# A change to a kernel

A Trainium2 kernel in raw Bass. Each change is traced through the code before it is run; then its result is given, and at the end why.

## The inputs

From the reference program:

~~~python
kernel_name = 'mk_decoder_postln_d1_seqx_r8_0e14db'
~~~

The reference program's inputs, by name, type and shape:

~~~text
x: float32 [32, 56, 128]
ctx_1024: float32 [32, 1500, 128]
L0_attn_w_attn: float32 [128, 384]
L0_attn_b_attn: float32 [384]
L0_attn_w_proj: float32 [128, 128]
L0_attn_b_proj: float32 [128]
L0_xattn_wq: float32 [128, 128]
L0_xattn_wk: float32 [128, 128]
L0_xattn_wv: float32 [128, 128]
L0_xattn_wo: float32 [128, 128]
L0_xattn_rel_bias: float32 [32, 16]
L0_ffn_w1_w: float32 [512, 128]
L0_ffn_w1_s: float32 [512]
L0_ffn_w2_w: float32 [512, 128]
L0_ffn_w2_s: float32 [512]
L0_ffn_h1_w: float32 [512, 512]
L0_ffn_h1_s: float32 [512]
L0_ffn_h2_w: float32 [512, 512]
L0_ffn_h2_s: float32 [512]
L0_ffn_w3_w: float32 [128, 512]
L0_ffn_w3_s: float32 [128]
~~~

## The kernel

This version passes the check below. Parts that the changes do not touch are left out, as marked.

~~~python
from contextlib import ExitStack
import numpy as np
import concourse.bass as bass
from concourse import mybir
F32 = mybir.dt.float32
BF16 = mybir.dt.bfloat16
ALU = mybir.AluOpType
ACT = mybir.ActivationFunctionType
AX = mybir.AxisListType
B, T, C, S = 32, 56, 128, 1500
H, DH = 16, 8
HID = 512
P = 128
EPS = 1e-5
TOK = B * T
GB = 8
NG = B // GB
GT = GB * T
TT = 2 * T
NTG = GT // TT
PAIRS = H // 2
SLOTS = 6
KRUNS = (3, 2, 1)
QPART = (0, 0, 0, 1, 1, 2)
ROWS = 2 * SLOTS * DH
C_ROW = ROWS
M_ROW = ROWS + 3
AUG = ROWS + 6
HT = H * T
HALF = HT // 2
ST = -(-S // P)
CH = 500
NCH = S // CH
RING = 3
BODY = 6
TRIPS = 4
NEAR = 146
URANGE = NEAR + T - 1
VG = 6
A_COLS, B_COLS = 3 * T, 2 * T
PIECES = 5
MASKED = -10000000000.0
LOWEST = -3.0e38
def st_rows(j):
    return min(P, S - j * P)
class Shared:
    pass
def stack_k(sp, d, m, u, signal):
    r = u % RING
    for a in range(2):
        row = a * SLOTS * DH
        for parts in KRUNS:
# ... lines 53 to 58 stand in the diff
        sb = lambda n, sh, dt=F32: ctx.enter_context(nc.sbuf_tensor(n, sh, dt))
        xt = m.xh[:, 0, :]
        qt, kt, at, qrest = (m.xh[:, i, :].rearrange("p (g n) -> p g n", g=NG) for i in (1, 2, 3, 4))
        res = m.x1[:, :, :].rearrange("p (g i) c -> p g i c", g=NG)
        wqkv, wproj, wq = sb("wqkv", [C, 3 * C]), sb("wproj", [C, C]), sb("wq", [C, C])
        bqk, bv, bproj, mask = sb("bqk", [C, 2]), sb("bv", [T, C]), sb("bproj", [TT, C]), sb("mask", [T, T])
        v = sb("v", [T, NG, GB, C])
        sc = sb("sc", [T, NG, GB, T])
        x1t = qt
        pt = at[0:T, :, :]
        smx, ssum, srec = sb("smx", [T, NG, GB]), sb("ssum", [T, NG, GB]), sb("srec", [T, NG, GB])
        stats, mv = sb("stats", [TT, NG, NTG, 6]), sb("mv", [TT, NG, NTG, 2])
        sd, rstd = sb("sd", [TT, NG, NTG]), sb("rstd", [TT, NG, NTG])
        qpart = sb("qpart", [C, 3, TOK], BF16)
        eps = sb("eps", [TT, 1])
# ... lines 74 to 80 stand in the diff
        ps = ctx.enter_context(nc.psum_tensor("sa_ps", [P, 8, 512], F32))
        s_ld, s_xn = sem("ld"), sem("xn")
        s_q, s_k, s_v, s_qe, s_ke, s_ve = (sem(n) for n in ("q", "k", "v", "qe", "ke", "ve"))
# ... lines 84 to 98 stand in the diff
            sp.dma_start(rel[:, :], d["rel_bias"]).then_inc(s_ur, 16)
            sp.dma_start(onehot[:, :], d["onehot"]).then_inc(s_ur, 16)
            sp.dma_start(wk[:, :], d["wk"]).then_inc(s_wk, 16)
            sp.dma_start(ctxt[0], d["ctxT"][0:C, :]).then_inc(s_cx[0], 16)
            for dst, src in ((wqkv, d["w_attn"]), (bqk, d["b_qk"]), (wproj, d["w_proj"]),
                             (wq, d["wq"]), (mask, d["mask"])):
                sp.dma_start(dst[:, :], src).then_inc(s_ld, 16)
            sp.dma_start(xt, d["xT"]).then_inc(s_ld, 16)
            sp.dma_start(bv[:, :], d["b_v"].broadcast_to([T, C])).then_inc(s_ld, 16)
            sp.dma_start(bproj[:, :], d["b_proj"].broadcast_to([TT, C])).then_inc(s_ld, 16)
            sp.dma_start(m.ident[:, :], d["ident"]).then_inc(s_ld, 16)
            sp.dma_start(m.x1[:, :, :], d["x"].rearrange("(i p) c -> p i c", p=TT)).then_inc(s_xn, 16)
            sp.dma_start(far[:, :], d["rel_bias"][31:32, :]).then_inc(s_far, 16)
            sp.wait_ge(s_ue, 1)
# ... lines 113 to 120 stand in the diff
                             c_parts[:, :, :]).then_inc(s_kz, 16)
            sp.wait_ge(s_ud, 16)
            skewed = d["skew"].rearrange("(p a) t u -> a p (t u)", a=2)
# ... lines 124 to 126 left out
            for n in range(RING):
# ... lines 128 to 132 left out
                sp.wait_ge(s_kw, 48 * (n + 1))
                stack_k(sp, d, m, n, s_kl)
            for g in range(NG):
# ... lines 136 to 143 stand in the diff
        def _(pool):
            nc.gpsimd.memset(m.qst[:, :, :, :], 0.0).then_inc(s_mem, 1)
            nc.gpsimd.memset(ones[:, :], 1.0).then_inc(s_mem, 1)
            nc.gpsimd.memset(eps[:, :], EPS).then_inc(s_xb, 1)
            for n in range(RING):
# ... lines 149 to 154 left out
                if n == 0:
                    pool.wait_ge(s_ld, NLD)
                    pool.wait_ge(s_xn, 16)
                    nc.gpsimd.tensor_tensor(m.x1[:, :, :], m.x1[:, :, :],
                                            bproj[:, :].unsqueeze(1).broadcast_to([TT, NG * NTG, C]),
                                            ALU.add).then_inc(s_xb, 1)
                    pool.wait_ge(s_xb, 2)
            pool.wait_ge(s_kr, 3 * RING)
            nc.gpsimd.memset(m.vals[:, :, :, :], 1.0).then_inc(s_mem, 1)
        @block.tensor
        def _(pe):
# ... lines 166 to 174 stand in the diff
                    for c in range(NCH):
                        if 3 * n + c >= 2:
# ... lines 177 to 186 stand in the diff
                        pe.wait_ge(s_nte, 2 * i)
                    for p in range(4):
                        cols = slice(p * TT, (p + 1) * TT)
                        nc.tensor.transpose(ps[:, 2, cols], m.near_nat[:, 4 * i + p, 0:P], m.ident[0:TT, 0:TT])
                        mm = nc.tensor.transpose(ps[0:NEAR - P, 3, cols], m.near_nat[:, 4 * i + p, P:NEAR],
                                                 m.ident[0:TT, 0:TT])
                    mm.then_inc(s_nt, 1)
                if st == 0:
# ... lines 195 to 198 left out
                    xg = xt[:, g * GT:(g + 1) * GT]
                    nc.tensor.matmul(ps[:, 0, 0:GT], wqkv[:, 0:C], xg, start=True, stop=True).then_inc(s_q, 1)
                    nc.tensor.matmul(ps[:, 1, 0:GT], wqkv[:, C:2 * C], xg, start=True, stop=True).then_inc(s_k, 1)
                    for b in range(GB):
                        mm = nc.tensor.matmul(ps[0:T, 2 + b // 4, (b % 4) * C:(b % 4 + 1) * C],
                                              xt[:, g * GT + b * T:g * GT + (b + 1) * T], wqkv[:, 2 * C:3 * C],
                                              start=True, stop=True)
                    mm.then_inc(s_v, 1)
                if st == 1:
# ... lines 208 to 211 left out
                    for b in range(GB):
                        mm = nc.tensor.matmul(ps[0:T, 4, b * T:(b + 1) * T], qt[:, g, b * T:(b + 1) * T],
                                              kt[:, g, b * T:(b + 1) * T], start=True, stop=True)
                    mm.then_inc(s_s, 1)
                if st == 2:
# ... lines 217 to 221 left out
                    for b in range(GB):
                        mm = nc.tensor.transpose(ps[0:T, 5, b * T:(b + 1) * T], sc[:, g, b, :], m.ident[0:T, 0:T])
                    mm.then_inc(s_pt, 1)
                if st == 3:
# ... lines 226 to 231 left out
                    for b in range(GB):
                        mm = nc.tensor.matmul(ps[:, 6, b * T:(b + 1) * T], v[:, g, b, :],
                                              pt[:, g, b * T:(b + 1) * T], start=True, stop=True)
                    mm.then_inc(s_o, 1)
                if st == 4:
                    pe.wait_ge(s_oe, g + 1)
                    if g:
                        pe.wait_ge(s_ye, g)
                    for i in range(NTG):
                        mm = nc.tensor.matmul(ps[0:TT, 7, i * C:(i + 1) * C], at[:, g, i * TT:(i + 1) * TT],
                                              wproj[:, :], start=True, stop=True)
                    mm.then_inc(s_y, 1)
                if st == 5:
# ... lines 245 to 248 left out
                    for i in range(NTG):
                        mm = nc.tensor.transpose(ps[:, 5, i * TT:(i + 1) * TT], m.x1[:, g * NTG + i, :],
                                                 m.ident[0:TT, 0:TT])
                    mm.then_inc(s_x1t, 1)
                if st == 6:
                    pe.wait_ge(s_x1e, g + 1)
                    pe.wait_ge(s_sm, NG)
                    if g:
                        pe.wait_ge(s_qr, g)
# ... lines 258 to 266 stand in the diff
                    for c in range(NCH):
                        act.wait_ge(s_kp, 3 * n + c + 1)
# ... lines 269 to 275 stand in the diff
                    nc.scalar.activation(qt[:, g, :], ps[:, 0, 0:GT], ACT.Identity, bias=bqk[:, 0:1]).then_inc(s_qe, 1)
                if st == 1:
                    act.wait_ge(s_sub, g + 1)
                    nc.scalar.activation(sc[:, g, :, :], sc[:, g, :, :], ACT.Exp).then_inc(s_e, 1)
                if st == 3:
                    act.wait_ge(s_o, g + 1)
                    nc.scalar.copy(at[:, g, :], ps[:, 6, 0:GT]).then_inc(s_oe, 1)
                if st == 4:
                    act.wait_ge(s_var, g + 1)
                    act.wait_ge(s_xb, 1)
                    nc.scalar.activation(sd[:, g, :], mv[:, g, :, 1], ACT.Sqrt, bias=eps[:, 0:1]).then_inc(s_sd, 1)
                if st == 5:
                    act.wait_ge(s_x1t, g + 1)
                    nc.scalar.copy(x1t[:, g, :], ps[:, 5, 0:GT]).then_inc(s_x1e, 1)
                if st == 6:
                    act.wait_ge(s_qx, g + 1)
                    nc.scalar.copy(qpart[:, 0, g * GT:(g + 1) * GT], ps[:, 4, 0:GT]).then_inc(s_q1, 1)
        @block.vector
        def _(dve):
            count = [0]
            def link(ins):
                count[0] += 1
                ins.then_inc(s_ch, 1)
                dve.wait_ge(s_ch, count[0])
# ... lines 300 to 307 stand in the diff
                    nc.vector.tensor_tensor(far_left[:, :], far[:, :], far_part[:, 0, :], ALU.subtract).then_inc(s_fp, 1)
                    dve.wait_ge(s_fp, 2)
                    nc.vector.tensor_copy(far_part[:, 1, :], far_left[:, :]).then_inc(s_fp, 1)
                    dve.wait_ge(s_fp, 3)
                    nc.vector.tensor_tensor(far_part[:, 2, :], far_left[:, :], far_part[:, 1, :],
                                            ALU.subtract).then_inc(s_fd, 1)
                    dve.wait_ge(s_fd, 1)
# ... lines 315 to 326 stand in the diff
                    dve.wait_ge(s_k, g + 1)
                    nc.vector.tensor_scalar(kt[:, g, :], ps[:, 1, 0:GT], bqk[:, 1:2], None, ALU.add).then_inc(s_ke, 1)
                    dve.wait_ge(s_v, g + 1)
                    nc.vector.tensor_tensor(v[:, g, :, :], ps[0:T, 2:4, :].rearrange("p a (b c) -> p (a b) c", b=4),
                                            bv[:, :].unsqueeze(1).broadcast_to([T, GB, C]), ALU.add).then_inc(s_ve, 1)
                if st == 1:
                    dve.wait_ge(s_s, g + 1)
                    nc.vector.scalar_tensor_tensor(
                        out=scg, in0=ps[0:T, 4, 0:GT].rearrange("p (b s) -> p b s", b=GB), scalar=float(C) ** -0.5,
                        in1=mask[:, :].unsqueeze(1).broadcast_to([T, GB, T]), op0=ALU.mult, op1=ALU.add).then_inc(s_sm, 1)
                    dve.wait_ge(s_sm, g + 1)
                    link(nc.vector.tensor_reduce(smx[:, g, :], scg, AX.X, ALU.max))
                    nc.vector.tensor_tensor(scg, scg, bc(smx), ALU.subtract).then_inc(s_sub, 1)
                if st == 2:
                    dve.wait_ge(s_e, g + 1)
# ... lines 342 to 347 stand in the diff
                    dve.wait_ge(s_y, g + 1)
                    dve.wait_ge(s_xb, 2)
                    nc.vector.tensor_tensor(res[:, g, :, :].rearrange("p i c -> p (i c)"), ps[0:TT, 7, :],
                                            res[:, g, :, :].rearrange("p i c -> p (i c)"),
                                            ALU.add).then_inc(s_ye, 1)
                    dve.wait_ge(s_ye, g + 1)
                    for i in range(NTG):
                        ins = nc.vector.bn_stats(stats[:, g, i, :], res[:, g, i, :])
                    link(ins)
# ... lines 357 to 362 stand in the diff
                        ins = nc.vector.tensor_scalar(m.x1[:, g * NTG + i, :], res[:, g, i, :], mv[:, g, i, 0:1],
                                                      rstd[:, g, i:i + 1], ALU.subtract, ALU.mult)
                    ins.then_inc(s_x1, 1)
                if st == 6:
                    q = lambda i: qpart[:, i, g * GT:(g + 1) * GT]
                    dve.wait_ge(s_q1, g + 1)
                    nc.vector.tensor_tensor(qrest[:, g, :], ps[:, 4, 0:GT], q(0), ALU.subtract).then_inc(s_qr, 1)
                    dve.wait_ge(s_qr, g + 1)
                    link(nc.vector.tensor_copy(q(1), qrest[:, g, :]))
                    nc.vector.tensor_tensor(q(2), qrest[:, g, :], q(1), ALU.subtract).then_inc(s_q3, 1)
def cross_attention_block(nc, d, m):
    with ExitStack() as ctx:
        sem = lambda n: ctx.enter_context(nc.semaphore("ca_" + n))
        sb = lambda n, sh, dt=F32: ctx.enter_context(nc.sbuf_tensor(n, sh, dt))
        wk, wv = sb("wk", [C, C]), sb("wv", [C, C])
        sel = sb("sel", [P, 2, P])
        ctxt = sb("ctxt", [C, RING, S])
        k_left, kpart = sb("k_left", [C, S]), sb("kpart", [C, 3, S], BF16)
        e_sb = sb("e_sb", [P, RING, HT])
        near_out = sb("near_out", [TT, 2, NEAR])
        cmax, nmax = sb("cmax", [TT, 2, 1 + NCH, PAIRS]), sb("nmax", [TT, PAIRS])
        nmp, nm_left = sb("nmp", [PAIRS, 3, TT], BF16), sb("nm_left", [PAIRS, TT])
        x_sb, den, rec = sb("x_sb", [P, PIECES * T]), sb("den", [P, PIECES * T]), sb("rec", [P, PIECES * T])
        max_ps = ctx.enter_context(nc.psum_tensor("max_ps", [P, 2, 512], F32))
        st_ps = ctx.enter_context(nc.psum_tensor("st_ps", [P, 2, 2, 512], F32))
        pv_ps = ctx.enter_context(nc.psum_tensor("pv_ps", [P, 512], F32))
        misc = ctx.enter_context(nc.psum_tensor("misc", [P, 512], F32))
        s_w = sem("w")
        s_ctx = [sem(f"ctx{r}") for r in range(RING)]
        s_kw, s_q = [sem(f"kw{i}") for i in range(3)], [sem(f"q{r}") for r in range(RING)]
        s_kl = [sem(f"kl{r}") for r in range(RING)]
        s_md = [sem(f"md{r}") for r in range(2)]
        s_mx, s_st, s_kp, s_vp, s_nt, s_pv, s_dn = (sem(n) for n in ("mx", "st", "kp", "vp", "nt", "pv", "dn"))
        s_k1, s_kf, s_k2, s_ve, s_ex, s_xr, s_nr, s_dr = (
            sem(n) for n in ("k1", "kf", "k2", "ve", "ex", "xr", "nr", "dr"))
        s_kr, s_k3, s_np = sem("kr"), sem("k3"), sem("np")
        s_mr, s_nb, s_nm, s_rc, s_xh = (sem(n) for n in ("mr", "nb", "nm", "rc", "xh"))
        block = ctx.enter_context(nc.Block())
# ... lines 401 to 412 left out
        def filled(g, n, ring, step):
            return BODY // ring * step * g + step * (n // ring + 1)
        def later(g, n):
            return not isinstance(g, int) or RING <= n < B
        def wait(eng, s, v):
            if not isinstance(v, int) or v > 0:
                eng.wait_ge(s, v)
        def live(g, n):
            return not isinstance(g, int) or 0 <= n < B
        FIRST = -2
        M0 = 6
        CHUNKS = PAIRS * NCH
# ... lines 425 to 427 left out
        def max_items(g, u, j):
            for i in range(2):
                lag, n = (1, 2 * (j + ST - M0) + i) if j < M0 else (2, 2 * (j - M0) + i)
                if live(g, u + lag):
                    yield lag, n, n // PAIRS, n % PAIRS
        def misc_user(g, u, j):
            user = MISC.get(j)
            return user if user and (later if user[0] == "k" else live)(g, u + user[2]) else None
        def misc_free(pe, g, u, j):
            for back in range(1, 4 * ST):
                uu, jj = u + (j - back) // ST, (j - back) % ST
                user = misc_user(g, uu, jj)
                if user:
                    kind, part, lag = user
                    n = batch(g, uu + lag)
                    if kind == "k":
                        pe.wait_ge(s_kf, 3 * (n - RING) + part + 1)
                    elif kind == "v":
                        pe.wait_ge(s_ve, 3 * n + part + 1)
                    else:
                        pe.wait_ge(s_dr if kind == "den" else s_nr, n + 1)
# ... lines 449 to 455 stand in the diff
                wait(pe, s_ex, batch(g, u) * ST + j - 1)
                K = st_rows(j)
                for p in range(PAIRS):
                    mm = nc.tensor.matmul(st_ps[0:K, j % 2, p // 4, (p % 4) * TT:(p % 4 + 1) * TT],
                                          m.kst[0:AUG, u % RING, p, j * P:j * P + K],
                                          m.qst[0:AUG, u % RING, p, :],
                                          start=True, stop=True)
                mm.then_inc(s_st, 1)
            def max_chunk(g, u, item):
# ... lines 465 to 472 stand in the diff
                                 m.kst[0:M_ROW, r, p, c * CH:(c + 1) * CH],
                                 start=True, stop=True).then_inc(s_mx, 1)
            def values_a(g, u, j):
                n = batch(g, u)
                wait(pe, s_ex, n * ST + j + 1)
# ... lines 478 to 480 left out
                K = st_rows(j)
                for q in range(4):
                    nc.tensor.matmul(pv_ps[32 * q:32 * q + 32, 0:A_COLS],
                                     m.vals[0:K, u % 2, j, 32 * q:32 * q + 32],
                                     e_sb[0:K, j % RING, q * A_COLS:(q + 1) * A_COLS],
                                     start=(j == 0), stop=(j == ST - 1), skip_group_check=True)
            def values_b(g, u, j):
                K = st_rows(j)
                for i in range(2):
                    q = i + 2 * (j % 2)
                    off = 4 * A_COLS + i * B_COLS
                    mm = nc.tensor.matmul(pv_ps[32 * q:32 * q + 32, A_COLS:A_COLS + B_COLS],
                                          m.vals[0:K, u % 2, j, 32 * (4 + i):32 * (5 + i)],
                                          e_sb[0:K, j % RING, off:off + B_COLS],
                                          start=False, stop=(j >= ST - 2), skip_group_check=True)
                mm.then_inc(s_pv, 1)
            def iteration(g, u):
                for j in range(ST):
                    if live(g, u):
# ... lines 500 to 503 left out
                    pv = (g, u - 1, ST - 2 + j) if j < 2 else (g, u, j - 2)
                    if live(g, pv[1]):
# ... lines 506 to 508 left out
                    if live(g, pv[1]):
                        values_b(*pv)
                    user = misc_user(g, u, j)
# ... lines 512 to 517 stand in the diff
                        if part == 0:
                            pe.wait_ge(s_ctx[r], filled(g, u + lag, RING, 16))
                        nc.tensor.matmul(misc[:, 0:CH], wk[:, :], ctxt[:, r, part * CH:(part + 1) * CH],
                                         start=True, stop=True).then_inc(s_kp, 1)
                    if kind == "v":
                        for i in range(4):
                            t = 4 * part + i
                            mm = nc.tensor.matmul(misc[0:st_rows(t), i * C:(i + 1) * C],
                                                  ctxt[:, r, t * P:t * P + st_rows(t)], wv[:, :],
                                                  start=True, stop=True)
                        mm.then_inc(s_vp, 1)
                    if kind == "den":
# ... lines 530 to 533 left out
                    if kind == "nmt":
                        pe.wait_ge(s_nm, n + 1)
                        nc.tensor.transpose(misc[0:PAIRS, 0:TT], nmax[:, :], m.ident[0:TT, 0:TT]).then_inc(s_nt, 1)
            run(iteration)(pe)
        @block.vector
        def _(dve):
            def iteration(g, u):
                b = batch(g, u)
                for j in range(ST):
                    if j < 2 and live(g, u):
                        dve.wait_ge(s_st, b * ST + j + 1)
                        if j == 0:
                            t, near = st_ps[:, 0, :, 0:HALF], m.near_t0[:, :].rearrange("p (a c) -> p a c", a=2)
                        else:
                            t = st_ps[0:NEAR - P, 1, :, 0:HALF].rearrange("p a (h t) -> p a h t", t=T)
                            t = t[:, :, :, T - NEAR + P:T]
                            near = m.near_t1[:, :].rearrange("p (a h t) -> p a h t", a=2, t=T)
                            near = near[:, :, :, T - NEAR + P:T]
                        nc.vector.tensor_tensor(t, t, near, ALU.add).then_inc(s_nb, 1)
                    for lag, n, c, p in max_items(g, u, j):
                        dve.wait_ge(s_mx, (b + lag) * CHUNKS + n + 1)
                        r = (u + lag) % 2
# ... lines 556 to 563 left out
                    if j == NM and live(g, u + 1):
# ... lines 565 to 568 left out
                    if live(g, u - 1):
# ... lines 570 to 575 left out
                        if j == XH:
                            dve.wait_ge(s_rc, 2 * b)
                            nc.vector.tensor_tensor(m.xh[:, :, bass.ds((b - 1) * T, T)],
                                                    x_sb[:, :].rearrange("p (i t) -> p i t", i=PIECES),
# ... lines 580 to 583 left out
        def _(act):
# ... lines 585 to 596 left out
            def iteration(g, u):
                b = batch(g, u)
                for j in range(ST):
                    if live(g, u):
# ... lines 601 to 603 left out
                        act.wait_ge(s_st, w + 1)
                        wait(act, s_pv, w - RING + 1)
                        K = st_rows(j)
                        nc.scalar.activation(e_sb[0:K, j % RING, :].rearrange("p (a c) -> p a c", a=2),
                                             st_ps[0:K, j % 2, :, 0:HALF], ACT.Exp).then_inc(s_ex, 1)
                    if j == 1 and live(g, u - 1):
                        act.wait_ge(s_pv, b * ST)
                        wait(act, s_xh, b - 1)
                        nc.scalar.copy(x_sb[:, :], pv_ps[:, 0:PIECES * T]).then_inc(s_xr, 1)
                    user = misc_user(g, u, j)
                    if user:
                        kind, part, lag = user
                        n = batch(g, u + lag)
                        if kind == "k":
                            act.wait_ge(s_kp, 3 * (n - RING) + part + 1)
                            if part == 0:
                                wait(act, s_kw[0], 16 * (n - RING))
                                wait(act, s_k3, n - RING)
                            cols = slice(part * CH, (part + 1) * CH)
                            nc.scalar.copy(kpart[:, 0, cols], misc[:, 0:CH]).then_inc(s_k1, 1)
                            nc.scalar.copy(k_left[:, cols], misc[:, 0:CH]).then_inc(s_kf, 1)
                        if kind == "v":
                            v_copy(n, u + lag, part)
                        if kind == "den":
                            act.wait_ge(s_dn, n + 1)
                            nc.scalar.copy(den[:, :], misc[:, 0:PIECES * T]).then_inc(s_dr, 1)
                        if kind == "nmt":
                            act.wait_ge(s_nt, n + 1)
                            if live(g, u):
                                act.wait_ge(s_md[u % 2], filled(g, u, 2, 48))
                            nc.scalar.copy(nmp[:, 0, :], misc[0:PAIRS, 0:TT])
                            nc.scalar.copy(nm_left[:, :], misc[0:PAIRS, 0:TT]).then_inc(s_nr, 1)
# ... lines 636 to 641 left out
        def _(pool):
            def iteration(g, u):
# ... lines 644 to 648 left out
                if live(g, u + 1):
# ... lines 650 to 667 left out
                    pool.wait_ge(s_k3, b + 1)
            run(iteration)(pool)
        @block.sync
# ... lines 671 to 690 stand in the diff
                if later(g, u + 3):
                    sp.wait_ge(s_k1, 3 * (b + 1))
                    store_k(u + 3, 0)
                if live(g, u + 4):
                    if live(g, u + 1):
# ... lines 696 to 700 left out
                if live(g, u + 1):
                    sp.wait_ge(s_np, 3 * (b + 2))
                    for i in range(3):
                        sp.dma_start(m.qst[M_ROW + i:M_ROW + i + 1, (u + 1) % RING, :, :],
# ... lines 705 to 708 left out
            for dst, src in ((wk, d["wk"]), (wv, d["wv"])):
                sp.dma_start(dst[:, :], src).then_inc(s_w, 16)
            for i in range(2):
# ... lines 712 to 717 stand in the diff
    KC = HID // P
# ... lines 719 to 725 stand in the diff
        res, x2 = sb("f_res", [TT, NG, NTG, C]), sb("x2", [TT, NG, NTG, C])
        stats, mv = sb("f_stats", [TT, NG, NTG, 6]), sb("f_mv", [TT, NG, NTG, 2])
        sd, rstd, eps = sb("f_sd", [TT, NG, NTG]), sb("f_rstd", [TT, NG, NTG]), sb("f_eps", [TT, 1])
        x2t = sb("x2t", [C, NG, GT])
        gate, ha, hb = sb("gate", [P, 2, GT]), sb("ha", [P, KC, NG, GT]), sb("hb", [P, KC, NG, GT])
        y3, out = sb("y3", [TT, 2, NTG, C]), sb("out_sb", [TT, NG, NTG, C])
        ps = ctx.enter_context(nc.psum_tensor("ff_ps", [P, 8, 512], F32))
        s_ld, s_y, s_ye, s_var, s_sd, s_x2, s_t, s_te = (sem(n) for n in ("ld", "y", "ye", "var", "sd", "x2", "t", "te"))
# ... lines 734 to 740 stand in the diff
        items += [("h2", g, o, 0) for g in range(NG) for o in range(KC)]
# ... lines 742 to 755 stand in the diff
                sp.dma_start(dst[:, :, :], d[src].rearrange("(k p) n -> p k n", p=P)).then_inc(s_ld, 16)
            for i in range(4):
                sp.dma_start(scales[:, i, :], d["scales"][i]).then_inc(s_ld, 16)
            sp.dma_start(s3[:, :], d["s3"].broadcast_to([TT, C])).then_inc(s_ld, 16)
            for g in range(NG):
                sp.wait_ge(s_o, g + 1)
                sp.dma_start(d["out"][g * GT:(g + 1) * GT, :].rearrange("(i p) c -> p i c", p=TT),
                             out[:, g, :, :]).then_inc(s_out, 16)
            sp.wait_ge(s_out, 16 * NG)
        @block.gpsimd
        def _(pool):
# ... lines 767 to 780 stand in the diff
                pe.wait_ge(s_x2, g + 1)
                if g:
                    pe.wait_ge(s_te, g)
                for i in range(NTG):
                    mm = nc.tensor.transpose(ps[:, 1, i * TT:(i + 1) * TT], x2[:, g, i, :], m.ident[0:TT, 0:TT])
                mm.then_inc(s_t, 1)
            def product(n):
                kind, g, o, w = items[n]
                free(pe, n)
                if kind == "in":
                    pe.wait_ge(s_te, g + 1)
                    mm = nc.tensor.matmul(ps[:, bank(n), 0:GT], (w1, w2)[w][:, o * P:(o + 1) * P], x2t[:, g, :],
                                          start=True, stop=True)
                else:
                    weights, src, s = (h1, ha, s_u) if kind == "h1" else (h2, hb, s_h1)
                    pe.wait_ge(s, (g + 1) * KC)
                    for k in range(KC):
# ... lines 798 to 813 stand in the diff
                pe.wait_ge(s_h2, (g + 1) * KC)
                if g >= 2:
                    pe.wait_ge(s_y3e, g - 1)
                for i in range(NTG):
                    for k in range(KC):
                        mm = nc.tensor.matmul(ps[0:TT, g % 2, i * C:(i + 1) * C], ha[:, k, g, i * TT:(i + 1) * TT],
                                              w3[:, k, :], start=(k == 0), stop=(k == KC - 1))
# ... lines 821 to 827 stand in the diff
                nc.scalar.activation(sd[:, g, :], mv[:, g, :, 1], ACT.Sqrt, bias=eps[:, 0:1]).then_inc(s_sd, 1)
            def transposed(g):
                act.wait_ge(s_t, g + 1)
# ... lines 831 to 839 stand in the diff
                    if g * KC + o >= 2:
# ... lines 841 to 848 stand in the diff
                        n = number[kind, g, o, 0]
                        act.wait_ge(s_mm, n + 1)
                        nc.scalar.activation(dst[:, o, g, :], ps[:, bank(n), 0:GT], ACT.Gelu,
                                             scale=scales[:, row, o:o + 1]).then_inc(s, 1)
            for g in range(NG):
                deviation(g, NG)
        @block.vector
        def _(dve):
            count = [0]
            def link(ins):
                count[0] += 1
                ins.then_inc(s_ch, 1)
                dve.wait_ge(s_ch, count[0])
            def norm(g, dst, done, last=0):
                for i in range(NTG):
                    ins = nc.vector.bn_stats(stats[:, g, i, :], res[:, g, i, :])
# ... lines 865 to 870 left out
                for i in range(NTG):
                    ins = nc.vector.tensor_scalar(dst[:, g, i, :], res[:, g, i, :], mv[:, g, i, 0:1],
                                                  rstd[:, g, i:i + 1], ALU.subtract, ALU.mult)
# ... lines 874 to 889 stand in the diff
                    dve.wait_ge(s_g, g * KC + o + 1)
                    nc.vector.scalar_tensor_tensor(out=ha[:, o, g, :], in0=ps[:, bank(n), 0:GT],
                                                   scalar=scales[:, 1, o:o + 1], in1=gate[:, o % 2, :],
                                                   op0=ALU.mult, op1=ALU.mult).then_inc(s_u, 1)
            for g in range(NG):
                dve.wait_ge(s_y3, g + 1)
                nc.vector.tensor_tensor(y3[:, g % 2, :, :], ps[0:TT, g % 2, :].rearrange("p (i c) -> p i c", i=NTG),
                                        s3[:, :].unsqueeze(1).broadcast_to([TT, NTG, C]), ALU.mult).then_inc(s_y3e, 1)
                dve.wait_ge(s_y3e, g + 1)
                link(nc.vector.tensor_tensor(res[:, g, :, :], y3[:, g % 2, :, :], x2[:, g, :, :], ALU.add))
                norm(g, out, s_o, NG)
def build(nc, d):
# ... lines 902 to 907 stand in the diff
        with ExitStack() as inner:
            ib = lambda n, sh, dt=F32: inner.enter_context(nc.sbuf_tensor(n, sh, dt))
            m.near_nat = ib("near_nat", [TT, PAIRS, NEAR])
            m.near_t0, m.near_t1 = ib("near_t0", [P, HT]), ib("near_t1", [NEAR - P, HT])
            m.kst, m.qst = ib("kst", [P, RING, PAIRS, S], BF16), ib("qst", [P, RING, PAIRS, TT], BF16)
            m.vals = ib("vals", [P, 2, ST, 32 * VG])
# ... lines 914 to 926 left out
def _selectors():
    out = np.zeros((2, P, P), np.float32)
# ... lines 929 to 933 left out
def _by_pair(w):
    return np.asarray(w).reshape(C, PAIRS, 2, DH).transpose(0, 2, 3, 1).reshape(C, C)
def _wo_pieces(wo):
    out = np.zeros((P, PIECES, C), wo.dtype)
    rows = wo.reshape(H, DH, C)
# ... lines 939 to 944 left out
def kernel(x, ctx_1024, L0_attn_w_attn, L0_attn_b_attn, L0_attn_w_proj, L0_attn_b_proj, L0_xattn_wq, L0_xattn_wk,
# ... lines 946 to 949 left out
    x, ctx = np.asarray(x), np.asarray(ctx_1024)
    flat = x.reshape(TOK, C)
    b_attn = np.asarray(L0_attn_b_attn)
    arrays = {
        "x": flat, "xT": flat.T, "ctxT": ctx.transpose(0, 2, 1).reshape(B * C, S),
        "w_attn": L0_attn_w_attn, "b_qk": b_attn[0:2 * C].reshape(2, C).T, "b_v": b_attn[2 * C:].reshape(1, C),
        "w_proj": L0_attn_w_proj, "b_proj": np.asarray(L0_attn_b_proj).reshape(1, C),
        "mask": np.where(np.tril(np.ones((T, T), bool)), 0.0, MASKED).astype(np.float32),
        "wq": _by_pair(L0_xattn_wq), "wk": _by_pair(L0_xattn_wk), "wv": L0_xattn_wv, "wo": _wo_pieces(np.asarray(L0_xattn_wo)),
        "rel_bias": L0_xattn_rel_bias, "onehot": _onehot(), "ident": np.eye(P, dtype=np.float32),
# ... lines 960 to 962 left out
        "scales": np.stack([np.asarray(a).reshape(HID // P, P).T
# ... lines 964 to 974 left out
    d["qslots"] = nc.dram_tensor("qslots", (2, SLOTS, C // 2, TOK), BF16, kind="Internal").ap()
# ... lines 976 to 979 left out
~~~

## The check

Each version is built for the chip and then run in the instruction-level simulator with its race detector on. The run must end, and the outputs must be finite and agree with the reference within bounds. A version can fail by a data race, a semaphore race, a deadlock, NaN or inf, wrong values, a read of memory that it has not written, or a refusal by the build. The simulator fills memory that was never written with NaN and refuses most reads of bytes that still belong to an earlier tile. The race detector takes semaphore waits and drains, with what follows from them, as order. Queue order serves between TensorE's matmuls and transposes, except in the row-tile case below; on another engine it does not order a compute instruction's write after an earlier compute instruction's read, whatever the distance. It also counts as data races, when nothing orders them, two engines on one PSUM bank and 32-partition quadrant, reads included; two matmuls from different row tiles of one tiling mode into one bank and quadrant; and two Pool instructions in which different Q7 cores both read or both write the same 16 partitions, the cores being counted from each operand's start partition. A wait on an engine's compute instruction covers its earlier compute instructions. Most reads of SBUF or PSUM bytes last written under another tensor's name are refused, padding included.

## Change 1, to the kernel above

~~~diff
--- before.py
+++ after.py
@@ -53,6 +53,11 @@
             sp.dma_start(m.kst[row:row + parts * DH, r, :, :],
                          d["kparts"][r, a, 0:parts, :, :].rearrange("i (e p) s -> (i e) p s", e=DH)).then_inc(signal, 16)
             row += parts * DH
+def stack_q(sp, d, m, n, u, signal):
+    for a in range(2):
+        sp.dma_start(m.qst[a * SLOTS * DH:(a + 1) * SLOTS * DH, u % RING, :, a * T:(a + 1) * T],
+                     d["qslots"][a, :, :, bass.ds(n * T, T)].rearrange(
+                         "i (e p) t -> (i e) p t", e=DH)).then_inc(signal, 16)
 def self_attention_block(nc, d, m):
     with ExitStack() as ctx:
         sem = lambda n: ctx.enter_context(nc.semaphore("sa_" + n))
@@ -74,7 +79,7 @@
         rel, onehot, u_sb = sb("rel", [32, H]), sb("onehot", [32, URANGE]), sb("u_sb", [H, URANGE])
         far, far_left = sb("far", [1, H]), sb("far_left", [1, H])
         far_part, c_parts = sb("far_part", [1, 3, H], BF16), sb("c_parts", [1, 3, HT], BF16)
-        ones = sb("ones", [AUG - ROWS, S], BF16)
+        ones = sb("ones", [AUG - ROWS, S // 2], BF16)
         flat = m.vals[:, :, :, :].rearrange("p a b c -> p (a b c)")
         ctxt, k_left = [flat[:, i * S:(i + 1) * S] for i in range(2)], flat[:, 2 * S:3 * S]
         wk, kpart = sb("wk0", [C, C]), sb("kpart0", [C, 3, S], BF16)
@@ -84,15 +89,21 @@
         s_s, s_sm, s_sub, s_e, s_p = (sem(n) for n in ("s", "sm", "sub", "e", "p"))
         s_pt, s_pte, s_o, s_oe, s_y, s_ye = (sem(n) for n in ("pt", "pte", "o", "oe", "y", "ye"))
         s_var, s_sd, s_x1, s_x1t, s_x1e = (sem(n) for n in ("var", "sd", "x1", "x1t", "x1e"))
-        s_qx, s_q1, s_qr, s_q3, s_out, s_ch, s_xb = (sem(n) for n in ("qx", "q1", "qr", "q3", "out", "ch", "xb"))
+        s_qx, s_q1, s_qr, s_q3, s_ql, s_ch, s_xb = (sem(n) for n in ("qx", "q1", "qr", "q3", "ql", "ch", "xb"))
         s_ur, s_u, s_ue, s_ud, s_un, s_nt, s_nte = (sem(n) for n in ("ur", "u", "ue", "ud", "un", "nt", "nte"))
         s_far, s_fp, s_fd, s_kz, s_mem, s_id = (sem(n) for n in ("far", "fp", "fd", "kz", "mem", "id"))
         s_cx = [sem(f"cx{n}") for n in range(RING)]
         s_wk, s_kp, s_kf, s_kr, s_kw, s_kl = (sem(n) for n in ("wk", "kp", "kf", "kr", "kw", "kl"))
         block = ctx.enter_context(nc.Block())
-        K_AT, K_BANK = {(0, 0): 0, (2, 0): 1, (3, 2): 2}, (6, 6, 2)
-        NEAR_AT = {(3, 3): 0, (3, 4): 1}
-        tau_stages = [(tau - st, st) for tau in range(NG + 6) for st in range(7) if 0 <= tau - st < NG]
+        K_AT, K_BANK = {0: 0, 3: 1, 5: 2}, (6, 6, 2)
+        NEAR_AT = {6: 0, 7: 1}
+        def schedule(stages):
+            number = {"pt": 2, "x1": 4}
+            for tau in range(NG + 6):
+                yield tau, "start"
+                for st in stages:
+                    if 0 <= tau - number.get(st, st) < NG:
+                        yield tau - number.get(st, st), st
         NLD = 16 * 9
         @block.sync
         def _(sp):
@@ -113,8 +124,8 @@
             sp.dma_start(d["skew"], u_sb[:, :].unsqueeze(1).broadcast_to([H, T, URANGE])).then_inc(s_ud, 16)
             sp.dma_start(ctxt[1], d["ctxT"][C:2 * C, :]).then_inc(s_cx[1], 16)
             sp.wait_ge(s_mem, 2)
-            sp.dma_start(m.kst[ROWS:AUG, :, :, :].rearrange("k r p s -> k (r p) s"),
-                         ones[:, :].unsqueeze(1).broadcast_to([AUG - ROWS, RING * PAIRS, S])).then_inc(s_kz, 16)
+            sp.dma_start(m.kst[ROWS:AUG, :, :, :].rearrange("k r p (a s) -> k (r p a) s", a=2),
+                         ones[:, :].unsqueeze(1).broadcast_to([AUG - ROWS, 2 * RING * PAIRS, S // 2])).then_inc(s_kz, 16)
             sp.wait_ge(s_fd, 4)
             for r in range(RING):
                 sp.dma_start(m.qst[C_ROW:C_ROW + 3, r, :, :].rearrange("i p c -> i (p c)"),
@@ -136,8 +147,12 @@
                 sp.wait_ge(s_q3, g + 1)
                 for slot, i in enumerate(QPART):
                     sp.dma_start(d["qslots"][:, slot, :, g * GT:(g + 1) * GT],
-                                 qpart[:, i, g * GT:(g + 1) * GT]).then_inc(s_out, 16)
-            sp.wait_ge(s_out, 16 * SLOTS * NG)
+                                 qpart[:, i, g * GT:(g + 1) * GT]).then_inc(m.s_qd[g], 16)
+                if g == 0:
+                    sp.wait_ge(m.s_qd[0], 16 * SLOTS)
+                    for n in range(RING):
+                        stack_q(sp, d, m, n, n, s_ql)
+            sp.wait_ge(s_ql, 32 * RING)
             sp.wait_ge(s_kz, 16 * (1 + RING))
             sp.wait_ge(s_kl, 96 * RING)
         @block.gpsimd
@@ -166,9 +181,9 @@
             pe.wait_ge(s_ur, 32)
             nc.tensor.matmul(ps[0:H, 5, 0:URANGE], rel[:, :], onehot[:, :], start=True, stop=True).then_inc(s_u, 1)
             pe.wait_ge(s_wk, 16)
-            for g, st in tau_stages:
-                if (g, st) in K_AT:
-                    n = K_AT[g, st]
+            for g, st in schedule((2, 4, 5, 6, 0, 1, 3)):
+                if st == "start" and g in K_AT:
+                    n = K_AT[g]
                     pe.wait_ge(s_cx[n], 16)
                     if K_BANK[n] == 2:
                         pe.wait_ge(s_ve, NG)
@@ -177,10 +192,10 @@
                             pe.wait_ge(s_kf, 3 * n + c - 1)
                         nc.tensor.matmul(ps[:, K_BANK[n] + c % 2, 0:CH], wk[:, :], ctxt[n % 2][:, c * CH:(c + 1) * CH],
                                          start=True, stop=True).then_inc(s_kp, 1)
-                if (g, st) == (0, 0):
+                if (g, st) == (0, "start"):
                     pe.wait_ge(s_ld, NLD)
-                if (g, st) in NEAR_AT:
-                    i = NEAR_AT[g, st]
+                if st == "start" and g in NEAR_AT:
+                    i = NEAR_AT[g]
                     pe.wait_ge(s_un, 32)
                     pe.wait_ge(s_kf, 3 * RING)
                     if i:
@@ -258,9 +273,9 @@
                     nc.tensor.matmul(ps[:, 4, 0:GT], wq[:, :], x1t[:, g, :], start=True, stop=True).then_inc(s_qx, 1)
         @block.scalar
         def _(act):
-            for g, st in tau_stages:
-                if (g, st) in K_AT:
-                    n = K_AT[g, st]
+            for g, st in schedule((5, 6, 4, 0, 3, 1)):
+                if st == "start" and g in K_AT:
+                    n = K_AT[g]
                     if n:
                         act.wait_ge(s_kw, 48 * n)
                         act.wait_ge(s_kr, 3 * n)
@@ -269,7 +284,7 @@
                         cols, src = slice(c * CH, (c + 1) * CH), ps[:, K_BANK[n] + c % 2, 0:CH]
                         nc.scalar.copy(kpart[:, 0, cols], src)
                         nc.scalar.copy(k_left[:, cols], src).then_inc(s_kf, 1)
-                if (g, st) == (0, 0):
+                if (g, st) == (0, "start"):
                     act.wait_ge(s_ld, NLD)
                 if st == 0:
                     act.wait_ge(s_q, g + 1)
@@ -300,8 +315,8 @@
             dve.wait_ge(s_u, 1)
             nc.vector.tensor_copy(u_sb[:, :], ps[0:H, 5, 0:URANGE]).then_inc(s_ue, 1)
             dve.wait_ge(s_ld, NLD)
-            for g, st in tau_stages:
-                if (g, st) == (0, 1):
+            for g, st in schedule((2, 4, 6, 0, 1, "pt", "x1")):
+                if (g, st) == (1, "start"):
                     dve.wait_ge(s_far, 16)
                     nc.vector.tensor_copy(far_part[:, 0, :], far[:, :]).then_inc(s_fp, 1)
                     dve.wait_ge(s_fp, 1)
@@ -315,12 +330,14 @@
                     for i in range(3):
                         nc.vector.tensor_copy(c_parts[:, i, :].rearrange("o (h t) -> o h t", h=H),
                                               far_part[:, i, :].unsqueeze(2).broadcast_to([1, H, T])).then_inc(s_fd, 1)
-                if (g, st) in NEAR_AT:
-                    i = NEAR_AT[g, st]
+                if st == "start" and g in NEAR_AT:
+                    i = NEAR_AT[g]
                     cols = slice(i * 4 * TT, (i + 1) * 4 * TT)
                     dve.wait_ge(s_nt, i + 1)
                     nc.vector.tensor_copy(m.near_t0[:, cols], ps[:, 2, 0:4 * TT]).then_inc(s_nte, 1)
                     nc.vector.tensor_copy(m.near_t1[:, cols], ps[0:NEAR - P, 3, 0:4 * TT]).then_inc(s_nte, 1)
+                if st == "start":
+                    continue
                 scg = sc[:, g, :, :]
                 bc = lambda a: a[:, g, :].unsqueeze(2).broadcast_to([T, GB, T])
                 if st == 0:
@@ -342,6 +359,7 @@
                     link(nc.vector.tensor_reduce(ssum[:, g, :], scg, AX.X, ALU.add))
                     link(nc.vector.reciprocal(srec[:, g, :], ssum[:, g, :]))
                     nc.vector.tensor_tensor(scg, scg, bc(srec), ALU.mult).then_inc(s_p, 1)
+                if st == "pt":
                     dve.wait_ge(s_pt, g + 1)
                     nc.vector.tensor_copy(pt[:, g, :], ps[0:T, 5, 0:GT]).then_inc(s_pte, 1)
                 if st == 4:
@@ -357,6 +375,7 @@
                     for i in range(NTG):
                         ins = nc.vector.bn_aggr(mv[:, g, i, :], stats[:, g, i, :])
                     ins.then_inc(s_var, 1)
+                if st == "x1":
                     dve.wait_ge(s_sd, g + 1)
                     link(nc.vector.reciprocal(rstd[:, g, :], sd[:, g, :]))
                     for i in range(NTG):
@@ -449,7 +468,6 @@
                     return
         @block.tensor
         def _(pe):
-            pe.wait_ge(s_w, 16 * 4)
             def scores(g, u, j):
                 if j == 0:
                     pe.wait_ge(s_md[u % 2], filled(g, u, 2, 48))
@@ -465,8 +483,8 @@
                 lag, n, c, p = item
                 r = (u + lag) % RING
                 if n == 0:
-                    pe.wait_ge(s_q[r], filled(g, u + lag, RING, 32))
                     if later(g, u + lag):
+                        pe.wait_ge(s_q[r], filled(g, u + lag - RING, RING, 32))
                         pe.wait_ge(s_kl[r], filled(g, u + lag - RING, RING, 96))
                 wait(pe, s_mr, batch(g, u + lag) * CHUNKS + n - 1)
                 nc.tensor.matmul(max_ps[0:TT, n % 2, 0:CH], m.qst[0:M_ROW, r, p, :],
@@ -512,6 +530,8 @@
                     if not user:
                         continue
                     kind, part, lag = user
+                    if isinstance(g, int) and u == -1:
+                        pe.wait_ge(s_w, 16 * 4)
                     misc_free(pe, g, u, j)
                     n, r = batch(g, u + lag), (u + lag) % RING
                     if kind == "k":
@@ -671,20 +691,13 @@
         def _(sp):
             def load_ctx(n, u):
                 sp.dma_start(ctxt[:, u % RING, :], d["ctxT"][bass.ds(n * C, C), :]).then_inc(s_ctx[u % RING], 16)
-            def load_q(n, u):
-                for a in range(2):
-                    sp.dma_start(m.qst[a * SLOTS * DH:(a + 1) * SLOTS * DH, u % RING, :, a * T:(a + 1) * T],
-                                 d["qslots"][a, :, :, bass.ds(n * T, T)].rearrange(
-                                     "i (e p) t -> (i e) p t", e=DH)).then_inc(s_q[u % RING], 16)
             def store_k(u, i):
                 sp.dma_start(d["kparts"][u % RING, :, i, :, :], kpart[:, i, :]).then_inc(s_kw[i], 16)
             def iteration(g, u):
                 b = batch(g, u)
-                if live(g, u + 2):
-                    if live(g, u - 1):
-                        sp.wait_ge(s_st, b * ST)
-                    load_q(b + 2, u + 2)
                 if later(g, u + 2):
+                    sp.wait_ge(s_st, b * ST)
+                    stack_q(sp, d, m, b + 2, u + 2, s_q[(u + 2) % RING])
                     for i in range(3):
                         sp.wait_ge(s_kw[i], 16 * b)
                     stack_k(sp, d, m, u + 2, s_kl[(u + 2) % RING])
@@ -712,6 +725,9 @@
                 sp.dma_start(sel[:, i, :], d["sel"][i]).then_inc(s_w, 16)
             for n in range(2):
                 load_ctx(n, n)
+            for g in range(NG):
+                sp.wait_ge(m.s_qd[g], 16 * SLOTS)
+            sp.dma_start(m.wo[:, :, :], d["wo"]).then_inc(m.s_wo, 16)
             run(iteration)(sp)
             sp.wait_ge(s_xh, B)
 def ffn_block(nc, d, m):
@@ -719,7 +735,6 @@
     with ExitStack() as ctx:
         sem = lambda n: ctx.enter_context(nc.semaphore("ff_" + n))
         sb = lambda n, sh, dt=F32: ctx.enter_context(nc.sbuf_tensor(n, sh, dt))
-        wo = sb("wo", [P, PIECES, C])
         w1, w2, w3 = sb("w1", [C, HID]), sb("w2", [C, HID]), sb("w3", [P, KC, C])
         h1, h2 = sb("h1", [P, KC, HID]), sb("h2", [P, KC, HID])
         scales, s3 = sb("scales", [P, 4, KC]), sb("s3", [TT, C])
@@ -734,7 +749,7 @@
         s_mm, s_g, s_u, s_h1, s_h2, s_y3, s_y3e = (sem(n) for n in ("mm", "g", "u", "h1", "h2", "y3", "y3e"))
         s_out, s_o, s_ch, s_eps = (sem(n) for n in ("out", "o", "ch", "eps"))
         block = ctx.enter_context(nc.Block())
-        NLD = 16 * 11
+        NLD = 16 * 10
         BANKS = 6
         items = [("in", g, o, w) for g in range(NG) for o in range(KC) for w in range(2)]
         items += [("h1", g, o, 0) for g in range(NG) for o in range(KC)]
@@ -742,14 +757,16 @@
         number = {it: n for n, it in enumerate(items)}
         def bank(n):
             return 2 + n % BANKS
+        Y_BANK = (0, 7, 6, 5)
         def free(pe, n):
+            if n < BANKS and bank(n) in Y_BANK:
+                pe.wait_ge(s_ye, Y_BANK.index(bank(n)) + 1)
             if n >= BANKS:
                 kind, g, o, w = items[n - BANKS]
                 s = {("in", 0): s_g, ("in", 1): s_u, ("h1", 0): s_h1, ("h2", 0): s_h2}[kind, w]
                 pe.wait_ge(s, g * KC + o + 1)
         @block.sync
         def _(sp):
-            sp.dma_start(wo[:, :, :], d["wo"]).then_inc(s_ld, 16)
             for dst, src in ((w1, "w1"), (w2, "w2")):
                 sp.dma_start(dst[:, :], d[src]).then_inc(s_ld, 16)
             for dst, src in ((w3, "w3"), (h1, "h1"), (h2, "h2")):
@@ -767,14 +784,11 @@
             nc.gpsimd.memset(eps[:, :], EPS).then_inc(s_eps, 1)
         @block.tensor
         def _(pe):
-            pe.wait_ge(s_ld, NLD)
             def project(g):
-                if g:
-                    pe.wait_ge(s_ye, g)
                 for i in range(NTG):
                     t0 = g * GT + i * TT
                     for k in range(PIECES):
-                        mm = nc.tensor.matmul(ps[0:TT, 0, i * C:(i + 1) * C], m.xh[:, k, t0:t0 + TT], wo[:, k, :],
+                        mm = nc.tensor.matmul(ps[0:TT, Y_BANK[g], i * C:(i + 1) * C], m.xh[:, k, t0:t0 + TT], m.wo[:, k, :],
                                               start=(k == 0), stop=(k == PIECES - 1))
                 mm.then_inc(s_y, 1)
             def transposes(g):
@@ -798,16 +812,16 @@
                         mm = nc.tensor.matmul(ps[:, bank(n), 0:GT], weights[:, k, o * P:(o + 1) * P], src[:, k, g, :],
                                               start=(k == 0), stop=(k == KC - 1))
                 mm.then_inc(s_mm, 1)
-            project(0)
-            project(1)
+            pe.wait_ge(m.s_wo, 16)
+            for g in range(NG):
+                project(g)
             transposes(0)
+            pe.wait_ge(s_ld, NLD)
             for g in range(NG):
                 for n in range(2 * KC * g, 2 * KC * (g + 1)):
                     product(n)
-                    if n == 2 * KC * g + 3 and g + 2 < NG:
-                        project(g + 2)
-                if g + 1 < NG:
-                    transposes(g + 1)
+                    if n == 2 * KC * g + KC and g + 1 < NG:
+                        transposes(g + 1)
             for n in range(2 * KC * NG, len(items)):
                 product(n)
             for g in range(NG):
@@ -821,7 +835,6 @@
                 mm.then_inc(s_y3, 1)
         @block.scalar
         def _(act):
-            act.wait_ge(s_ld, NLD)
             act.wait_ge(s_eps, 1)
             def deviation(g, last=0):
                 act.wait_ge(s_var, last + g + 1)
@@ -831,9 +844,10 @@
                 nc.scalar.copy(x2t[:, g, :], ps[:, 1, 0:GT]).then_inc(s_te, 1)
             deviation(0)
             transposed(0)
-            for g in range(NG):
-                if g + 1 < NG:
-                    deviation(g + 1)
+            for g in range(1, NG):
+                deviation(g)
+            act.wait_ge(s_ld, NLD)
+            for g in range(NG):
                 for o in range(KC):
                     n = number["in", g, o, 0]
                     act.wait_ge(s_mm, n + 1)
@@ -841,8 +855,8 @@
                         act.wait_ge(s_u, g * KC + o - 1)
                     nc.scalar.activation(gate[:, o % 2, :], ps[:, bank(n), 0:GT], ACT.Silu,
                                          scale=scales[:, 0, o:o + 1]).then_inc(s_g, 1)
-                if g + 1 < NG:
-                    transposed(g + 1)
+                    if o == KC // 2 and g + 1 < NG:
+                        transposed(g + 1)
             for kind, row, dst, s in (("h1", 2, hb, s_h1), ("h2", 3, ha, s_h2)):
                 for g in range(NG):
                     for o in range(KC):
@@ -874,16 +888,15 @@
                 ins.then_inc(done, 1)
             def first(g):
                 dve.wait_ge(s_y, g + 1)
-                nc.vector.tensor_tensor(res[:, g, :, :].rearrange("p i c -> p (i c)"), ps[0:TT, 0, :],
+                nc.vector.tensor_tensor(res[:, g, :, :].rearrange("p i c -> p (i c)"), ps[0:TT, Y_BANK[g], :],
                                         m.x1[:, g * NTG:(g + 1) * NTG, :].rearrange("p i c -> p (i c)"),
                                         ALU.add).then_inc(s_ye, 1)
                 dve.wait_ge(s_ye, g + 1)
                 norm(g, x2, s_x2)
+            for g in range(NG):
+                first(g)
             dve.wait_ge(s_ld, NLD)
-            first(0)
-            for g in range(NG):
-                if g + 1 < NG:
-                    first(g + 1)
+            for g in range(NG):
                 for o in range(KC):
                     n = number["in", g, o, 1]
                     dve.wait_ge(s_mm, n + 1)
@@ -902,6 +915,9 @@
     with ExitStack() as ctx:
         sb = lambda n, sh, dt=F32: ctx.enter_context(nc.sbuf_tensor(n, sh, dt))
         m = Shared()
+        m.s_qd = [ctx.enter_context(nc.semaphore(f"qd{g}")) for g in range(NG)]
+        m.s_wo = ctx.enter_context(nc.semaphore("wo_ready"))
+        m.wo = sb("wo_sb", [P, PIECES, C])
         m.ident = sb("ident_sb", [P, P])
         m.x1 = sb("x1", [TT, NG * NTG, C])
         m.xh = sb("xh", [P, PIECES, TOK])
~~~

### Trace

1. Hunks in order.
- `stack_q` becomes module level (`m.qst`, `d["qslots"]`).
- `ones` halves to [6, 750], and the `kst` constant-row DMA is re-viewed.
- `s_out` gives way to `s_ql` and `m.s_qd[g]`.
- `schedule` replaces `tau_stages`, with per-engine stage orders, "start" slots and the DVE stages "pt" and "x1".
- The self-attention (SA) SP stacks q for batches 0 to 2.
- Cross-attention (CA): the `s_w` wait moves, the `s_q` count changes, `load_q` goes, and SP waits `m.s_qd` and loads `m.wo`.
- FFN: `wo` leaves, `NLD` is 10, `Y_BANK` is (0, 7, 6, 5), and loops and waits are reordered.
- `build`: new shared semaphores and `m.wo` of 2560 bytes.

2. Does SA still fit?
- Shared: ident 512, x1 8192, xh 35840, wo 2560 = 47104.
- Inner: near_nat 4672, near_t0/t1 7168, kst 72000, qst 5376, vals 18432 = 107648.
- SA: weights, biases and mask 3816; v 16384; sc 7168; smx/ssum/srec 384; stats to rstd 640; qpart 10752; eps 4; rel/onehot/u_sb 1672; far tensors 224; c_parts 5376; ones 1500; wk0 512; kpart0 9000 = 57432.
- The total is 212184, against about 208 KiB usable (the Trainium skill's SBUF page). Rounding each tensor to 32 bytes adds about 136. It fits; a full-size `ones` would not. CA totals 51736 locally, less than SA.

3. Constant rows: a (r p a) merge has one stride of 750 elements, since r steps 12000, p steps 1500 and a steps 750. Both sides are [6, 48, 750], so all 1500 columns in 24 slots are written.

4. Early q: `memset(m.qst)` is ordered by `sp.wait_ge(s_mem, 2)`. After group 0, `wait_ge(m.s_qd[0], 96)` covers six DMAs to `qslots`. Batches 0 to 2 read columns 0..167, inside group 0's 448. Six DMAs raise `s_ql` to 96 = 32*3, which SP waits for. The c_parts rows start at 96 and stay apart.

5. Nothing in SA now waits for `m.s_qd[1..3]`, so those DMAs may still read `qpart` when CA reuses its bytes. Which CA tensors lie there?
- With stack placement, `qpart` is at local 28416..39168. CA has wk, wv and sel to 2048, ctxt to about 20060, k_left to about 26080, kpart to about 35100, e_sb to about 45860.
- The early `load_ctx(0)` and `load_ctx(1)` end at 14048. Only kpart and e_sb overlap.
- e_sb is written after `s_st`; scores wait `s_md[0]` at 48, the nmp row DMAs that SP issues in `iteration`, after all its `s_qd` waits.
- kpart is first written for batch 3. Its PE product waits `s_ctx[0]` at 32, and the second load into that slot is also issued in `iteration`. near_out, cmax and the rest lie above `qpart`. Both overlaps are ordered through SP.

6. CA q counts: batch 3 waits filled(0, 0, 3, 32) = 32, its first CA load; batch 6 waits 64. In the loop 64 per trip matches two loads per slot per six batches. Overwriting slot (u+2)%3 waits `s_st` at b*ST, so batch b-1's scores are done. At u=1 that is 12, covering batch 0. Group 1 to 3 reads of `qslots` follow SP's `s_qd` waits.

7. `s_w`: which PE use comes first? At u=-2 only max chunks for batch 0 run, using qst and kst. `vals` has two slots, so its lag must be 1. nmt also has lag 1, k needs n ≥ 3, and den is later. The first misc user at u=-1 waits 64, four DMAs. The MISC table itself is left out.

8. SA schedule: do the engines still meet?
- tau 3: PE start runs K1 in banks 6 and 7, before st3 of g=0 first takes bank 6. The st3 waits are left out; K1 preceded this stage in the old order too, so `s_kf` at 6 means the same. Bank 7 at tau 4 follows `s_oe`, which ACT raises after K1's copies.
- tau 4: PE st4(0) needs `s_oe` 1, from ACT at tau 3. DVE st4(0) raises `s_var`, ACT st4 raises `s_sd`, and DVE "x1" comes last.
- tau 5: K2 waits `s_ve` 4, met at tau 3. PE does st2(3), st4(1), st5(0), st3(2). Should st5 need all four `s_pte`, DVE reaches "pt"(3) after st2(3) and st4(1), whose inputs PE already issued. ACT st5(0) then st4(1) feeds DVE x1(1), behind pt(3). No cycle.
- tau 6: near 0 waits `s_kf` 9, from K2 at tau 5. DVE st6(0) needs ACT st6(0), which precedes ACT st4(2). The tail to tau 9 repeats this.
- The "start" entries with g up to 9 never index, because DVE has `continue` and the others compare `st` to integers.

9. Splitting DVE stages: "x1" reads `mv` after `s_sd`, which ACT raises having waited `s_var`. `pt` waits `s_pt`. `at` overwrites `pt` only after `s_o`. x1t over qt follows the scores that read it.

10. K1's first chunk reuses bank 6 with only `s_kf` ≥ 2, while chunk 2 was also in bank 6. By tau 3 PE st1(0), reading qt, has needed ACT's st0 copy, issued after all K0 copies; this closes it unless the unseen `s_qe` wait is missing.

11. FFN: four projections use separate banks. Products 3, 4 and 5 land in banks 5, 6 and 7 and wait `s_ye` 4, 3 and 2, matching `Y_BANK.index+1`. Bank 0 returns only for the final products, later still. `NLD` counts 2+3+4+1 = 10.
- DVE runs first(0..3); norm(1) needs ACT deviation(1), behind transposed(0), which needs PE transposes(0) and `s_x2` 1 from norm(0). It progresses.
- Transposes(g+1) follow n = 8g+4; ACT's transposed(g+1) follows silu o=2, n = 8g+4. For g=3 both are skipped. Gate reuse waits `s_u`, fed by earlier products.
- ACT and DVE wait `s_ld` before using scales, PE before w1.

12. `m.wo` has its own bytes, is written in CA, and PE waits `m.s_wo` 16 before `project(0)`.

13. No fault stands. The riskiest access is CA writing kpart and e_sb over `qpart` with DMAs pending; `sp.wait_ge(m.s_qd[g], 16 * SLOTS)` before `run(iteration)(sp)` closes it. The left-out SA waits and the thin space margin are the residual doubt. The forecast is a pass.

Verdict before the run: it passes the check (chance of passing: 82 in 100).

### Result

The version failed with a data race.

~~~text
RaceCondition: Single-core race (core 0)
READ(ctxt) without proper synchronization with prior op WRITE(ctxt) that updates ca_ctx0 to 16, but this READ only waited on ca_ctx0 >= 0. The prior op is SDMA packets on HWDGE queue of SP (qSPDynamicHW) engines 0,1,2,3,4,5,6,7,8,9,10,11,12,13,14,15 (#85 on engine 0).
Prior Instruction I-8064 :  SP DMACopy out=[dt.float32@ctxt_set:[[4500, 128], [1, 1500]]] in=[dt.float32@in_ctxT_set:[[1500, 128], [1, 1500]]] queue=qSPDynamicHW mode=Copy oob_is_err=True cce_op=AluOpType.bypass single_packet=False ant_dge_precooked=True  update:S[ca_ctx0]+=16
Current Instruction I-815 :  PE Matmult wait:S[ca_w]>=64 out=[dt.float32@misc_set:[[512, 128], [1, 128]]] in=[dt.float32@wv_set:[[128, 128], [1, 128]], dt.float32@ctxt_set:[[4500, 128], [1, 128]]] start_tensor_calc=True stop_tensor_calc=True tile_size=(128, 128) tile_position=(0, 0) 
~~~

## Trying a fix

The message sets the PE product of `ctxt` and `wv` into `misc` (kind "v", carrying `ca_w` >= 64, hence u = -1 and batch 0) against SP's load that takes `ca_ctx0` to 16; PE has waited for `ca_ctx0` >= 0 only. The "k" branch alone waits on `s_ctx[r]`, and it serves batches from `RING` on. Before, chunk 0 of batches 0 to 2 waited for `s_q[r]` at 32; those q loads likely followed the ctx loads on SP's queue, whose strongly ordered increments then covered them. Moving that wait under `later` with count `u + lag - RING` removed the cover. The q change is intended, so the "v" branch must wait for its own slot's fill.

~~~diff
--- before.py
+++ after.py
@@ -541,4 +541,6 @@
                                          start=True, stop=True).then_inc(s_kp, 1)
                     if kind == "v":
+                        if part == 0:
+                            pe.wait_ge(s_ctx[r], filled(g, u + lag, RING, 16))
                         for i in range(4):
                             t = 4 * part + i
~~~

Batches 0, 1 and 2 now wait for 16 on their own slot, and later batches repeat the count that their "k" product already met. The count needs no further load, so it should not deadlock. The slot's next load likely follows the last value product, hence this wait, which keeps the semaphore safe. No bytes are added. The remaining risk is a second access that leaned on the removed q wait, or a fault in the reordered FFN that this race hid. Chance of passing: 82 in 100.

The patched version passed the check.

The run confirms that the "v" wait on `s_ctx[r]` closes the reported race and that no other fault shows; the patched version was not run on a chip. It cures the fault for batch 0 and gives up nothing: from batch 3 on, the "k" product has already met the same count. That batch 2's context load came before its q load, and that the slot's next load follows the value product, rests on left-out lines.

## Why change 1 failed

The deciding rule is that the full count of a DMA covers that DMA and, through the strongly ordered increments, earlier DMAs of the same queue on the engines that it uses, but never a later DMA. SP issues the four `s_w` loads before `load_ctx(n, n)`, so `s_w` at 64 says nothing about the context. Before the change, SP issued `load_q` in `iteration`, after the first two `load_ctx` calls, so the q wait protected them. The Trainium skill's page on DMA agrees: only the full 16 shows that the data landed, and the increment is a strongly ordered write, which lands only after every earlier write from that engine. A chip could read stale bytes (not run).

The trace in hindsight. The gap lies in steps 6 and 7: what they state holds, but both stop short. Step 6 recounted `s_q` only for batches 3 and 6 and never asked what the removed wait for batches 0 to 2 had carried besides q. Step 7 placed the first misc user at u=-1, then checked only `s_w`: "The first misc user at u=-1 waits 64, four DMAs." It treated those four loads as all that the product needs, though the "v" matmul also reads `ctxt[:, r, t * P:t * P + st_rows(t)]`. Step 5 had already cited the `s_ctx[0]` wait, at 32, for batch 3's k product.

The printed code showed it: the wait on `s_ctx[r]` sat under `if kind == "k":` alone, and that kind needs n ≥ `RING`. Step 13's "No fault stands" was therefore false, and its riskiest access, the reuse of `qpart` bytes, was not the one reported. The space sums of step 2 and the q counts of step 6 hold on recount.

To carry over. When a change drops or narrows a semaphore wait on a DMA, list every earlier operation that the wait also covered, earlier DMAs of the same queue on the same engines included, and find for each later access that relied on it, such as the "v" product's read of `ctxt`, another wait that still orders it.
